# A change to a kernel

A Trainium2 kernel in Tile for eight cores. Each change is traced through the code before it is run; then its result is given, and at the end why.

## The inputs

From the reference program:

~~~python
kernel_name = 'mk_xattn_ffn_d1_seqx_r8_90b915'
~~~

The reference program's inputs, by name, type and shape, before any split over the cores:

~~~text
x: bfloat16 [2, 512, 128]
ctx_1024: bfloat16 [2, 77, 128]
L0_xattn_Wq: bfloat16 [128, 128]
L0_xattn_bq: bfloat16 [128]
L0_xattn_Wk: bfloat16 [128, 128]
L0_xattn_bk: bfloat16 [128]
L0_xattn_Wv: bfloat16 [128, 128]
L0_xattn_bv: bfloat16 [128]
L0_xattn_Wo: bfloat16 [128, 128]
L0_xattn_bo: bfloat16 [128]
L0_ffn_switch_w: bfloat16 [128, 8]
L0_ffn_switch_b: bfloat16 [8]
L0_ffn_w1: bfloat16 [8, 128, 512]
L0_ffn_b1: bfloat16 [8, 512]
L0_ffn_w2: bfloat16 [8, 512, 128]
L0_ffn_b2: bfloat16 [8, 128]
~~~

## The kernel

This version passes the check below.

~~~python
from concourse import mybir
import concourse.bass as bass
BF = mybir.dt.bfloat16
FH = mybir.dt.float16
FP = mybir.dt.float32
U32 = mybir.dt.uint32
OP = mybir.AluOpType
ACT = mybir.ActivationFunctionType
T = 128
D = 128
H = 16
SK = 77
KP = 80
HK = H * KP
NCH = HK // 128
E = 8
F = 512
NC4 = F // 128
XC = 138
C_EPS, C_LG, C_MN = 128, 129, 137
EPS = 1e-5
def input_shard_spec():
    return {
        "x": ("core_a", ("core_b", "hbm"), None),
        "ctx_1024": ("core_a", None, None),
    }
def kernel(tc, ins, outs):
    nc = tc.nc
    out = outs[0]
    V, S, G, PE = nc.vector, nc.scalar, nc.gpsimd, nc.tensor
    with (
        tc.sbuf_pool(name="sb", bufs=1) as sb,
        tc.tile_pool(name="ps", bufs=1, space=bass.MemoryType.PSUM) as ps,
    ):
        def pst(shape, tag, bufs, name):
            return ps.tile(shape, FP, tag=tag, bufs=bufs, name=name)
        x = sb.tile([T, D], BF, name="x")
        ctx = sb.tile([SK, D], BF, name="ctx")
        wq = sb.tile([D, D], BF, name="wq")
        wk = sb.tile([D, D], BF, name="wk")
        wv = sb.tile([D, D], BF, name="wv")
        wo = sb.tile([D, D], BF, name="wo")
        nc.sync.dma_start(out=x[:], in_=ins["x"][0])
        nc.scalar.dma_start(out=ctx[:], in_=ins["ctx_1024"][0])
        nc.sync.dma_start(out=wk[:], in_=ins["L0_xattn_Wk"][:, :])
        nc.scalar.dma_start(out=wq[:], in_=ins["L0_xattn_Wq"][:, :])
        nc.sync.dma_start(out=wv[:], in_=ins["L0_xattn_Wv"][:, :])
        nc.scalar.dma_start(out=wo[:], in_=ins["L0_xattn_Wo"][:, :])
        bq = sb.tile([D, 1], BF, name="bq")
        bk = sb.tile([D, 1], BF, name="bk")
        bv = sb.tile([D, 1], BF, name="bv")
        bo = sb.tile([D, 1], BF, name="bo")
        sw = sb.tile([D, E], BF, name="sw")
        sbr = sb.tile([1, E], BF, name="sbr")
        b1 = sb.tile([E, F], BF, name="b1")
        b2 = sb.tile([E, D], BF, name="b2")
        col = lambda n: ins[n][:].rearrange("(p o) -> p o", o=1)
        nc.gpsimd.dma_start(out=bk[:], in_=col("L0_xattn_bk"))
        nc.gpsimd.dma_start(out=sw[:], in_=ins["L0_ffn_switch_w"][:, :])
        nc.gpsimd.dma_start(out=bv[:], in_=col("L0_xattn_bv"))
        nc.gpsimd.dma_start(out=bq[:], in_=col("L0_xattn_bq"))
        nc.gpsimd.dma_start(out=bo[:], in_=col("L0_xattn_bo"))
        nc.gpsimd.dma_start(
            out=sbr[:], in_=ins["L0_ffn_switch_b"][:].rearrange("(o e) -> o e", o=1)
        )
        w1 = [sb.tile([D, 4, F], BF, name=f"w1_{i}") for i in range(2)]
        w2 = [sb.tile([128, 4, F], BF, name=f"w2_{i}") for i in range(2)]
        for i in range(2):
            nc.sync.dma_start(
                out=w1[i][:],
                in_=ins["L0_ffn_w1"][4 * i : 4 * i + 4].rearrange("e d f -> d e f"),
            )
            nc.sync.dma_start(
                out=w2[i][:].rearrange("p e (c d) -> p e c d", c=NC4),
                in_=ins["L0_ffn_w2"][4 * i : 4 * i + 4].rearrange(
                    "e (p c) d -> p e c d", c=NC4
                ),
            )
        nc.gpsimd.dma_start(out=b1[:], in_=ins["L0_ffn_b1"][:, :])
        nc.gpsimd.dma_start(out=b2[:], in_=ins["L0_ffn_b2"][:, :])
        ones = sb.tile([128, 128], FH, name="ones")
        V.memset(ones[:], 1.0)
        ident = sb.tile([128, 128], FH, name="ident")
        G.affine_select(
            out=ident[:], in_=ones[:], pattern=[[-1, 128]], compare_op=OP.is_equal,
            fill=0.0, base=0, channel_multiplier=1,
        )
        identb = sb.tile([128, 128], BF, name="identb")
        V.tensor_copy(identb[:], ident[:])
        rhsE = sb.tile([128, XC], FH, name="rhsE")
        V.memset(rhsE[:, C_EPS:C_EPS + 1], 0.0)
        V.memset(rhsE[:, C_MN:C_MN + 1], 1.0 / 128)
        V.tensor_scalar(rhsE[:, 0:D], ident[:], -1.0 / 128, None, OP.add)
        mask = sb.tile([128, H, KP], FH, name="mask")
        V.memset(mask[:], 1.0)
        G.affine_select(
            out=mask[:], in_=mask[:], pattern=[[-8, H], [0, KP]],
            compare_op=OP.is_ge, fill=0.0, base=0, channel_multiplier=1,
        )
        G.affine_select(
            out=mask[:], in_=mask[:], pattern=[[8, H], [0, KP]],
            compare_op=OP.is_ge, fill=0.0, base=7, channel_multiplier=-1,
        )
        oneh = sb.tile([E, E, 128], FH, name="oneh")
        V.memset(oneh[:], 1.0)
        G.affine_select(
            out=oneh[:], in_=oneh[:], pattern=[[-1, E], [0, 128]],
            compare_op=OP.is_equal, fill=0.0, base=0, channel_multiplier=1,
        )
        nhalf = sb.tile([128, 1], FP, name="nhalf")
        V.memset(nhalf[:], -0.5)
        ei = sb.tile([128, E], FP, name="ei")
        G.iota(ei[:], pattern=[[1, E]], base=0, channel_multiplier=0,
               allow_small_or_imprecise_dtypes=True)
        import numpy as np
        epsv = float(np.sqrt(np.float64(128 * EPS)))
        eh = float(np.float16(epsv))
        el = float(np.float16(epsv - eh))
        epc = sb.tile([1, 2], FH, name="epc")
        V.memset(epc[:, 0:1], eh)
        V.memset(epc[:, 1:2], el)
        def transp(src, n, name):
            p = pst([128, 128], "tr", 2, "p_" + name)
            PE.matmul(p[:, :n], lhsT=src, rhs=identb[:n, :n], start=True, stop=True)
            return p
        p = transp(ctx[:], SK, "ctx")
        ctxT = sb.tile([D, SK], BF, name="ctxT")
        V.tensor_copy(ctxT[:], p[:, :SK])
        p = transp(wk[:], D, "wk")
        wkT = sb.tile([D, D], BF, name="wkT")
        S.copy(wkT[:], p[:])
        p = transp(x[:], D, "x")
        xT = sb.tile([D, T], BF, name="xT")
        S.copy(xT[:], p[:])
        st = sb.tile([T, 6], FP, name="st")
        V.bn_stats(st[:], x[:])
        mv = sb.tile([T, 2], FP, name="mv")
        V.bn_aggr(mv[:], st[:])
        ve = sb.tile([T, 1], FP, name="ve")
        V.tensor_scalar(ve[:], mv[:, 1:2], EPS, None, OP.add)
        rs1 = sb.tile([T, 1], FP, name="rs1")
        G.tensor_tensor(rs1[:], ve[:], nhalf[:], OP.pow)
        pk = pst([128, 128], "tr", 2, "p_kT")
        PE.matmul(pk[:, :SK], lhsT=wkT[:], rhs=ctxT[:], start=True, stop=True)
        kT = sb.tile([D, KP], FH, name="kT")
        V.memset(kT[:], 0.0)
        S.activation(kT[:, :SK], pk[:, :SK], ACT.Identity, bias=bk[:])
        kTm = sb.tile([D, H, KP], FH, name="kTm")
        V.tensor_tensor(
            kTm[:], kT[:].unsqueeze(1).broadcast_to([D, H, KP]), mask[:], OP.mult
        )
        p = transp(wq[:], D, "wq")
        wqT = sb.tile([D, D], BF, name="wqT")
        S.copy(wqT[:], p[:])
        p = pst([128, 128], "tr", 2, "p_xc")
        PE.matmul(p[:], lhsT=rhsE[:, 0:D], rhs=xT[:], start=True, stop=True)
        xcT = sb.tile([D, T], FH, name="xcT")
        V.tensor_copy(xcT[:], p[:])
        p = pst([128, 128], "tr", 2, "p_qt")
        PE.matmul(p[:], lhsT=xcT[:], rhs=wqT[:], start=True, stop=True)
        qt = sb.tile([T, D], FH, name="qt")
        S.copy(qt[:], p[:])
        dg1 = sb.tile([T, T], FH, name="dg1")
        V.tensor_scalar(dg1[:], ident[:], rs1[:], None, OP.mult)
        p = pst([128, 128], "tr", 2, "p_q")
        PE.matmul(p[:], lhsT=qt[:], rhs=dg1[:], start=True, stop=True)
        qT = sb.tile([D, T], FH, name="qT")
        V.tensor_scalar(qT[:], p[:], bq[:], None, OP.add)
        at = sb.tile([128, NCH, T], FH, name="at")
        kflat = kTm[:].rearrange("p h k -> p (h k)")
        for g0, gn in ((0, 4), (4, 4), (8, 2)):
            sc = pst([128, 512], "big", 5, f"sc{g0}")
            for j in range(gn):
                c = g0 + j
                PE.matmul(
                    sc[:, j * T:(j + 1) * T], lhsT=kflat[:, c * 128:(c + 1) * 128],
                    rhs=qT[:], start=True, stop=True,
                )
            S.activation(
                at[:, g0:g0 + gn, :].rearrange("p c t -> p (c t)"), sc[:, :gn * T],
                ACT.Sigmoid, scale=float(1.0 / np.sqrt(8.0)),
            )
        p = transp(wv[:], D, "wv")
        wvT = sb.tile([D, D], BF, name="wvT")
        V.tensor_copy(wvT[:], p[:])
        pv = pst([128, 128], "tr", 2, "p_vT")
        PE.matmul(pv[:, :SK], lhsT=wvT[:], rhs=ctxT[:], start=True, stop=True)
        vT = sb.tile([D, KP], FH, name="vT")
        V.memset(vT[:], 0.0)
        V.tensor_scalar(vT[:, :SK], pv[:, :SK], bv[:], None, OP.add)
        vTm = sb.tile([D, H, KP], FH, name="vTm")
        V.tensor_tensor(
            vTm[:], vT[:].unsqueeze(1).broadcast_to([D, H, KP]), mask[:], OP.mult
        )
        p = pst([128, 128], "tr", 2, "p_csw")
        PE.matmul(p[:, :E], lhsT=rhsE[:, 0:D], rhs=sw[:], start=True, stop=True)
        V.tensor_copy(rhsE[:, C_LG:C_LG + E], p[:, :E])
        cswl = sb.tile([D, E], FH, name="cswl")
        V.tensor_tensor(cswl[:], p[:, :E], rhsE[:, C_LG:C_LG + E], OP.subtract)
        p = pst([128, XC], "tr", 2, "p_woE")
        PE.matmul(p[:], lhsT=wo[:], rhs=rhsE[:], start=True, stop=False)
        PE.matmul(p[:, C_LG:C_LG + E], lhsT=wo[:], rhs=cswl[:], start=False, stop=True)
        woE = sb.tile([D, XC], FH, name="woE")
        V.tensor_copy(woE[:], p[:])
        woL = sb.tile([D, E], FH, name="woL")
        V.tensor_tensor(
            woL[:], p[:, C_LG:C_LG + E], woE[:, C_LG:C_LG + E], OP.subtract
        )
        vo = sb.tile([128, NCH, XC], FH, name="vo")
        vflat = vTm[:].rearrange("p h k -> p (h k)")
        for gi, (g0, gn) in enumerate(((0, 3), (3, 3), (6, 3), (9, 1))):
            p = pst([128, 3, XC], "big", 5, f"p_vo{g0}")
            for j in range(gn):
                c = g0 + j
                PE.matmul(p[:, j, :], lhsT=vflat[:, c * 128:(c + 1) * 128],
                          rhs=woE[:], start=True, stop=False)
                PE.matmul(p[:, j, C_LG:C_LG + E],
                          lhsT=vflat[:, c * 128:(c + 1) * 128],
                          rhs=woL[:], start=False, stop=True)
            V.tensor_copy(vo[:, g0:g0 + gn, :], p[:, :gn, :])
        bob = sb.tile([D, T], BF, name="bob")
        V.tensor_copy(bob[:], bo[:].broadcast_to([D, T]))
        x1 = pst([T, XC], "x1", 1, "x1")
        lg = slice(C_LG, C_LG + E)
        PE.matmul(x1[:], lhsT=xT[:], rhs=rhsE[:], start=True, stop=False)
        PE.matmul(x1[:, lg], lhsT=xT[:], rhs=cswl[:], start=False, stop=False)
        PE.matmul(x1[:], lhsT=bob[:], rhs=rhsE[:], start=False, stop=False)
        PE.matmul(x1[:, lg], lhsT=bob[:], rhs=cswl[:], start=False, stop=False)
        for i in range(2):
            PE.matmul(x1[:, C_EPS:C_EPS + 1], lhsT=ones[0:1, :],
                      rhs=epc[:, i:i + 1], start=False, stop=False)
        for c in range(NCH):
            PE.matmul(x1[:], lhsT=at[:, c, :], rhs=vo[:, c, :],
                      start=False, stop=(c == NCH - 1))
        junk = sb.tile([T, D + 1], FP, name="junk")
        v2 = sb.tile([T, 1], FP, name="v2")
        S.activation(junk[:], x1[:, 0:D + 1], ACT.Square,
                     scale=float(1.0 / np.sqrt(128.0)), accum_out=v2[:])
        rs2 = sb.tile([T, 1], FP, name="rs2")
        G.tensor_tensor(rs2[:], v2[:], nhalf[:], OP.pow)
        x1f = sb.tile([T, D], BF, name="x1f")
        V.tensor_copy(x1f[:], x1[:, 0:D])
        dg2 = sb.tile([T, T], FH, name="dg2")
        V.tensor_scalar(dg2[:], ident[:], rs2[:], None, OP.mult)
        p = pst([128, 128], "big", 5, "p_xn2")
        PE.matmul(p[:], lhsT=x1f[:], rhs=dg2[:], start=True, stop=True)
        xn2T = sb.tile([D, T], BF, name="xn2T")
        V.tensor_copy(xn2T[:], p[:])
        psb = pst([T, E], "tr", 2, "p_sb")
        PE.matmul(psb[:], lhsT=ones[0:1, :], rhs=sbr[:], start=True, stop=True)
        sbb = sb.tile([T, E], FP, name="sbb")
        V.tensor_copy(sbb[:], psb[:])
        acc0 = sb.tile([T, D], FP, name="acc0")
        lgt = sb.tile([T, E], FP, name="lgt")
        V.scalar_tensor_tensor(lgt[:], x1[:, lg], rs2[:], sbb[:], OP.mult, OP.add)
        mx = sb.tile([T, E], FP, name="mx")
        V.max(mx[:], lgt[:])
        ix = sb.tile([T, E], U32, name="ix")
        V.max_index(ix[:], mx[:], lgt[:])
        ixf = sb.tile([T, 1], FP, name="ixf")
        V.tensor_copy(ixf[:], ix[:, 0:1])
        dl = sb.tile([T, E], FP, name="dl")
        V.tensor_scalar(dl[:], lgt[:], mx[:, 0:1], None, OP.subtract)
        th = sb.tile([T, E], FP, name="th")
        S.activation(th[:], dl[:], ACT.Tanh, scale=0.5)
        den = sb.tile([T, E], FP, name="den")
        V.tensor_scalar(den[:], th[:], -1.0, 1.0, OP.mult, OP.add)
        V.reciprocal(den[:], den[:])
        ex = sb.tile([T, E], FP, name="ex")
        sm = sb.tile([T, 1], FP, name="sm")
        V.scalar_tensor_tensor(ex[:], th[:], 1.0, den[:], OP.add, OP.mult,
                               accum_out=sm[:])
        pr = sb.tile([T, 1], FP, name="pr")
        V.reciprocal(pr[:], sm[:])
        wr = sb.tile([T, E], FP, name="wr")
        V.tensor_scalar(wr[:], ei[:], ixf[:], pr[:], OP.is_equal, OP.mult)
        mean = sb.tile([T, 1], FP, name="mean")
        V.tensor_copy(mean[:], x1[:, C_MN:C_MN + 1])
        V.tensor_scalar(acc0[:], x1[:, 0:D], mean[:], None, OP.add)
        acc = acc0
        res = sb.tile([T, D], BF, name="res")
        for e in range(E):
            z = pst([128, NC4, T], "big", 5, f"z{e}")
            for c in range(NC4):
                PE.matmul(z[:, c, :], lhsT=b1[:, c::NC4], rhs=oneh[:, e, :],
                          start=True, stop=False)
                PE.matmul(z[:, c, :], lhsT=w1[e // 4][:, e % 4, c::NC4], rhs=xn2T[:],
                          start=False, stop=True)
            h = sb.tile([128, NC4, T], BF, tag="h", bufs=3, name=f"h{e}")
            S.activation(h[:], z[:], ACT.Gelu_apprx_tanh)
            y = pst([T, D], "tr", 2, f"y{e}")
            PE.matmul(y[:], lhsT=oneh[:, e, :], rhs=b2[:], start=True, stop=False)
            for c in range(NC4):
                PE.matmul(y[:], lhsT=h[:, c, :],
                          rhs=w2[e // 4][:, e % 4, c * D:(c + 1) * D],
                          start=False, stop=(c == NC4 - 1))
            nxt = res if e == E - 1 else sb.tile([T, D], FP, tag="acc", bufs=3,
                                                 name=f"acc{e + 1}")
            V.scalar_tensor_tensor(nxt[:], y[:], wr[:, e:e + 1], acc[:],
                                   OP.mult, OP.add)
            acc = nxt
        every = sb.tile([T, 8, D], BF, name="every")
        with tc.collective(
            replica_groups=[list(range(8))], shared_outs=[every[:]], sems=1
        ) as cc:
            (recv,) = cc.sems
            inc = cc.remote_dma_broadcast_einops(
                every[:], res[:], remote_sem=recv, repeat="R p f -> S p R f"
            )
            cc.wait_inc(recv, inc, acquire=[every[:]])
        nc.sync.dma_start(
            out=out[:, :, :].rearrange("b (r p) d -> p (b r) d", p=T), in_=every[:]
        )
~~~

## The check

Each version is built for the chip and then run in the instruction-level simulator with its race detector on. The run must end, and the outputs must be finite and agree with the reference within bounds. A version can fail by a data race, a semaphore race, a deadlock, NaN or inf, wrong values, a read of memory that it has not written, or a refusal by the build. The simulator fills memory that was never written with NaN and refuses most reads of bytes that still belong to an earlier tile. Tile gives a tile its slot at its first write; tiles of one tag take their slots in the order in which the code first writes them, while other ready work may be reordered; a deadlock over slots is found when the kernel is built.

## Change 1, to the kernel above

~~~diff
--- before.py
+++ after.py
@@ -1,11 +1,21 @@
+import functools
+import numpy as np
 from concourse import mybir
 import concourse.bass as bass
+from concourse.kernels.custom_comms.operand import DstId, remote_transfer
+from concourse.libnrt import (
+    TRN2_NUM_CORES_PER_NODE,
+    PhysicalAddress,
+    get_dma_mask_from_physical,
+    logical_to_physical_core_id,
+)
 BF = mybir.dt.bfloat16
 FH = mybir.dt.float16
 FP = mybir.dt.float32
 U32 = mybir.dt.uint32
 OP = mybir.AluOpType
 ACT = mybir.ActivationFunctionType
+ENG = mybir.EngineType
 T = 128
 D = 128
 H = 16
@@ -19,295 +29,390 @@
 XC = 138
 C_EPS, C_LG, C_MN = 128, 129, 137
 EPS = 1e-5
+NODE = TRN2_NUM_CORES_PER_NODE
 def input_shard_spec():
     return {
         "x": ("core_a", ("core_b", "hbm"), None),
         "ctx_1024": ("core_a", None, None),
     }
+@functools.cache
+def plan(node_id_4):
+    phys = [
+        logical_to_physical_core_id(lg, node_id_4, trn_type="TRN2") for lg in range(NODE)
+    ]
+    prog = {}
+    for lg, ps in enumerate(phys):
+        pd = phys[lg - lg % 8]
+        prog[ps] = (lg % 8, pd, get_dma_mask_from_physical(ps, pd))
+    return tuple(prog[p] for p in range(NODE))
 def kernel(tc, ins, outs):
     nc = tc.nc
-    out = outs[0]
-    V, S, G, PE = nc.vector, nc.scalar, nc.gpsimd, nc.tensor
     with (
         tc.sbuf_pool(name="sb", bufs=1) as sb,
         tc.tile_pool(name="ps", bufs=1, space=bass.MemoryType.PSUM) as ps,
     ):
-        def pst(shape, tag, bufs, name):
-            return ps.tile(shape, FP, tag=tag, bufs=bufs, name=name)
-        x = sb.tile([T, D], BF, name="x")
-        ctx = sb.tile([SK, D], BF, name="ctx")
-        wq = sb.tile([D, D], BF, name="wq")
-        wk = sb.tile([D, D], BF, name="wk")
-        wv = sb.tile([D, D], BF, name="wv")
-        wo = sb.tile([D, D], BF, name="wo")
-        nc.sync.dma_start(out=x[:], in_=ins["x"][0])
-        nc.scalar.dma_start(out=ctx[:], in_=ins["ctx_1024"][0])
-        nc.sync.dma_start(out=wk[:], in_=ins["L0_xattn_Wk"][:, :])
-        nc.scalar.dma_start(out=wq[:], in_=ins["L0_xattn_Wq"][:, :])
-        nc.sync.dma_start(out=wv[:], in_=ins["L0_xattn_Wv"][:, :])
-        nc.scalar.dma_start(out=wo[:], in_=ins["L0_xattn_Wo"][:, :])
-        bq = sb.tile([D, 1], BF, name="bq")
-        bk = sb.tile([D, 1], BF, name="bk")
-        bv = sb.tile([D, 1], BF, name="bv")
-        bo = sb.tile([D, 1], BF, name="bo")
-        sw = sb.tile([D, E], BF, name="sw")
-        sbr = sb.tile([1, E], BF, name="sbr")
-        b1 = sb.tile([E, F], BF, name="b1")
-        b2 = sb.tile([E, D], BF, name="b2")
-        col = lambda n: ins[n][:].rearrange("(p o) -> p o", o=1)
-        nc.gpsimd.dma_start(out=bk[:], in_=col("L0_xattn_bk"))
-        nc.gpsimd.dma_start(out=sw[:], in_=ins["L0_ffn_switch_w"][:, :])
-        nc.gpsimd.dma_start(out=bv[:], in_=col("L0_xattn_bv"))
-        nc.gpsimd.dma_start(out=bq[:], in_=col("L0_xattn_bq"))
-        nc.gpsimd.dma_start(out=bo[:], in_=col("L0_xattn_bo"))
-        nc.gpsimd.dma_start(
-            out=sbr[:], in_=ins["L0_ffn_switch_b"][:].rearrange("(o e) -> o e", o=1)
-        )
-        w1 = [sb.tile([D, 4, F], BF, name=f"w1_{i}") for i in range(2)]
-        w2 = [sb.tile([128, 4, F], BF, name=f"w2_{i}") for i in range(2)]
-        for i in range(2):
-            nc.sync.dma_start(
-                out=w1[i][:],
-                in_=ins["L0_ffn_w1"][4 * i : 4 * i + 4].rearrange("e d f -> d e f"),
+        every = sb.tile([T, 7, D], BF, name="every")
+        with tc.manual_schedule(
+            engines={ENG.PE, ENG.Activation, ENG.DVE, ENG.Pool, ENG.SP}
+        ):
+            res = body(tc, nc, sb, ps, ins)
+        gather(tc, nc, sb, res, every, outs[0])
+def gather(tc, nc, sb, res, every, out):
+    same = plan(0) == plan(1)
+    rows = lambda b, r0, n: out[b, r0 * T:(r0 + n) * T, :].rearrange(
+        "(r p) d -> p r d", p=T
+    )
+    nc.sync.dma_start(out=rows(0, 0, 1), in_=res[:].unsqueeze(1))
+    with tc.collective(
+        replica_groups=[list(range(8))], shared_outs=[every[:]], sems=1
+    ) as cc:
+        for arm in tc.SwitchCoreId([ENG.Pool], n=NODE if same else 4 * NODE):
+            rank, dst, mask = plan(arm.node_id_4 & 1)[arm.pa.phys]
+            pa = PhysicalAddress.from_phys(dst)
+            if rank:
+                cc.remote_dma_fused([
+                    remote_transfer(
+                        dst_ids=[DstId(rid=pa.rid, pnc=pa.pnc)],
+                        dma_engine_mask=mask,
+                        remote_sem=cc.sems[0].sem,
+                        src=res[:],
+                        dst=every[:, rank - 1, :],
+                    )
+                ])
+            else:
+                cc.wait_entry_barrier(synchronizes=[every[:]])
+                total = 0
+                for m in plan(arm.node_id_4 & 1):
+                    if m[1] == arm.pa.phys and m[0]:
+                        total += bin(m[2]).count("1")
+                cc.wait_inc(cc.sems[0], total, acquire=[every[:]])
+    nc.sync.dma_start(out=rows(0, 1, 3), in_=every[:, 0:3, :])
+    nc.scalar.dma_start(out=rows(1, 0, 4), in_=every[:, 3:7, :])
+def body(tc, nc, sb, ps, ins):
+    V, S, G, PE, SP = nc.vector, nc.scalar, nc.gpsimd, nc.tensor, nc.sync
+    def pst(shape, tag, bufs, name):
+        return ps.tile(shape, FP, tag=tag, bufs=bufs, name=name)
+    def tr(name):
+        return pst([128, 128], "tr", 2, "p_" + name)
+    def tl(name, shape, dt=FH):
+        return sb.tile(shape, dt, name=name)
+    x = tl("x", [T, D], BF)
+    ctx = tl("ctx", [SK, D], BF)
+    wq = tl("wq", [D, D], BF)
+    wk = tl("wk", [D, D], BF)
+    wv = tl("wv", [D, D], BF)
+    wo = tl("wo", [D, D], BF)
+    bq = tl("bq", [D, 1], BF)
+    bk = tl("bk", [D, 1], BF)
+    bv = tl("bv", [D, 1], BF)
+    bo = tl("bo", [D, 1], BF)
+    sw = tl("sw", [D, E], BF)
+    sbb = tl("sbb", [T, E], BF)
+    b1p = tl("b1p", [128, 128], BF)
+    b2p = tl("b2p", [128, D], BF)
+    w1 = [tl(f"w1_{i}", [D, 2, F], BF) for i in range(4)]
+    w2 = [tl(f"w2_{i}", [128, 2, NC4, D], BF) for i in range(4)]
+    col = lambda n: ins[n][:].rearrange("(p o) -> p o", o=1)
+    SP.dma_start(out=x[:], in_=ins["x"][0])
+    SP.dma_start(out=ctx[:], in_=ins["ctx_1024"][0])
+    SP.dma_start(out=wk[:], in_=ins["L0_xattn_Wk"][:, :])
+    SP.dma_start(out=wq[:], in_=ins["L0_xattn_Wq"][:, :])
+    SP.dma_start(out=wv[:], in_=ins["L0_xattn_Wv"][:, :])
+    SP.dma_start(out=sw[:], in_=ins["L0_ffn_switch_w"][:, :])
+    SP.dma_start(out=wo[:], in_=ins["L0_xattn_Wo"][:, :])
+    for i in range(4):
+        SP.dma_start(
+            out=w1[i][:],
+            in_=ins["L0_ffn_w1"][2 * i:2 * i + 2].rearrange("e d f -> d e f"),
+        )
+        SP.dma_start(
+            out=w2[i][:],
+            in_=ins["L0_ffn_w2"][2 * i:2 * i + 2].rearrange(
+                "e (c p) d -> p e c d", p=128
+            ),
+        )
+    dum = tl("dum", [128, 1], FP)
+    ones = tl("ones", [128, 128])
+    ident = tl("ident", [128, 128])
+    hm = tl("hm", [128, H])
+    rhsE = tl("rhsE", [128, XC])
+    mask = tl("mask", [128, H, KP])
+    epc = tl("epc", [128, 2])
+    nhalf = tl("nhalf", [128, 1], FP)
+    ei = tl("ei", [128, E], FP)
+    kT = tl("kT", [D, KP])
+    vT = tl("vT", [D, KP])
+    wrp = tl("wrp", [128, 128])
+    epsv = float(np.sqrt(np.float64(128 * EPS)))
+    eh = float(np.float16(epsv))
+    el = float(np.float16(epsv - eh))
+    V.memset(ones[:], 1.0)
+    V.memset(dum[:], 0.0)
+    V.memset(hm[:], 1.0)
+    V.memset(epc[:, 0:1], eh)
+    V.memset(epc[:, 1:2], el)
+    V.memset(nhalf[:], -0.5)
+    V.memset(rhsE[:, C_EPS:C_EPS + 1], 0.0)
+    V.memset(rhsE[:, C_MN:C_MN + 1], 1.0 / 128)
+    V.memset(kT[:], 0.0)
+    V.memset(vT[:], 0.0)
+    V.memset(b1p[:], 0.0)
+    V.memset(b2p[:], 0.0)
+    V.memset(wrp[:], 0.0)
+    S.activation(dum[:], dum[:], ACT.Sigmoid)
+    G.affine_select(
+        out=ident[:], in_=ones[:], pattern=[[-1, 128]], compare_op=OP.is_equal,
+        fill=0.0, base=0, channel_multiplier=1,
+    )
+    G.affine_select(
+        out=hm[:], in_=hm[:], pattern=[[-8, H]], compare_op=OP.is_ge,
+        fill=0.0, base=0, channel_multiplier=1,
+    )
+    G.affine_select(
+        out=hm[:], in_=hm[:], pattern=[[8, H]], compare_op=OP.is_ge,
+        fill=0.0, base=7, channel_multiplier=-1,
+    )
+    G.dma_start(out=bk[:], in_=col("L0_xattn_bk"))
+    G.dma_start(out=bq[:], in_=col("L0_xattn_bq"))
+    G.dma_start(out=bv[:], in_=col("L0_xattn_bv"))
+    hh = H // 2
+    V.tensor_scalar(rhsE[:, 0:D], ident[:], -1.0 / 128, None, OP.add)
+    V.tensor_copy(mask[:, 0:hh, :], hm[:, 0:hh].unsqueeze(2).broadcast_to([128, hh, KP]))
+    S.copy(mask[:, hh:, :], hm[:, hh:].unsqueeze(2).broadcast_to([128, hh, KP]))
+    p_x, p_c = tr("x"), tr("ctx")
+    PE.matmul(p_x[:], lhsT=x[:], rhs=ident[:], start=True, stop=True)
+    PE.matmul(p_c[:, :SK], lhsT=ctx[:], rhs=ident[:SK, :SK], start=True, stop=True)
+    st = tl("st", [T, 6], FP)
+    V.bn_stats(st[:], x[:])
+    xT = tl("xT", [D, T], BF)
+    S.copy(xT[:], p_x[:])
+    mv = tl("mv", [T, 2], FP)
+    V.bn_aggr(mv[:], st[:])
+    ve = tl("ve", [T, 1], FP)
+    V.tensor_scalar(ve[:], mv[:, 1:2], EPS, None, OP.add)
+    ctxT = tl("ctxT", [D, SK], BF)
+    V.tensor_copy(ctxT[:], p_c[:, :SK])
+    rs1 = tl("rs1", [T, 1], FP)
+    G.tensor_tensor(rs1[:], ve[:], nhalf[:], OP.pow)
+    G.dma_start(out=bo[:], in_=col("L0_xattn_bo"))
+    G.affine_select(
+        out=epc[:], in_=epc[:], pattern=[[0, 2]], compare_op=OP.is_equal,
+        fill=0.0, base=0, channel_multiplier=1,
+    )
+    G.dma_start(
+        out=sbb[:],
+        in_=ins["L0_ffn_switch_b"][:].rearrange("(o e) -> o e", o=1).broadcast_to([T, E]),
+    )
+    G.dma_start(
+        out=b1p[0:32, :], in_=ins["L0_ffn_b1"][:, :].rearrange("e (c p) -> (e c) p", p=128)
+    )
+    G.dma_start(out=b2p[0:E, :], in_=ins["L0_ffn_b2"][:, :])
+    G.iota(ei[:], pattern=[[1, E]], base=0, channel_multiplier=0,
+           allow_small_or_imprecise_dtypes=True)
+    p_xc = tr("xc")
+    PE.matmul(p_xc[:], lhsT=rhsE[:, 0:D], rhs=xT[:], start=True, stop=True)
+    p_wk = tr("wk")
+    PE.matmul(p_wk[:], lhsT=wk[:], rhs=ident[:], start=True, stop=True)
+    xcT = tl("xcT", [D, T])
+    V.tensor_copy(xcT[:], p_xc[:])
+    wkT = tl("wkT", [D, D], BF)
+    S.copy(wkT[:], p_wk[:])
+    p_wq = tr("wq")
+    PE.matmul(p_wq[:], lhsT=wq[:], rhs=ident[:], start=True, stop=True)
+    p_k = tr("kT")
+    PE.matmul(p_k[:, :SK], lhsT=wkT[:], rhs=ctxT[:], start=True, stop=True)
+    wqT = tl("wqT", [D, D], BF)
+    S.copy(wqT[:], p_wq[:])
+    V.tensor_scalar(kT[:, :SK], p_k[:, :SK], bk[:], None, OP.add)
+    dg1 = tl("dg1", [T, T])
+    V.tensor_scalar(dg1[:], ident[:], rs1[:], None, OP.mult)
+    kTm = tl("kTm", [D, H, KP])
+    for h0, h1 in ((0, 8), (8, 16)):
+        V.tensor_tensor(
+            kTm[:, h0:h1, :], kT[:].unsqueeze(1).broadcast_to([D, h1 - h0, KP]),
+            mask[:, h0:h1, :], OP.mult,
+        )
+    p_wv = tr("wv")
+    PE.matmul(p_wv[:], lhsT=wv[:], rhs=ident[:], start=True, stop=True)
+    p_qt = tr("qt")
+    PE.matmul(p_qt[:], lhsT=xcT[:], rhs=wqT[:], start=True, stop=True)
+    wvT = tl("wvT", [D, D], BF)
+    S.copy(wvT[:], p_wv[:])
+    qt = tl("qt", [T, D])
+    S.copy(qt[:], p_qt[:])
+    p_v = tr("vT")
+    PE.matmul(p_v[:, :SK], lhsT=wvT[:], rhs=ctxT[:], start=True, stop=True)
+    p_q = tr("q")
+    PE.matmul(p_q[:], lhsT=qt[:], rhs=dg1[:], start=True, stop=True)
+    qT = tl("qT", [D, T])
+    S.activation(qT[:], p_q[:], ACT.Identity, bias=bq[:])
+    V.tensor_scalar(vT[:, :SK], p_v[:, :SK], bv[:], None, OP.add)
+    p_cs = tr("csw")
+    PE.matmul(p_cs[:, :E], lhsT=rhsE[:, 0:D], rhs=sw[:], start=True, stop=True)
+    V.tensor_copy(rhsE[:, C_LG:C_LG + E], p_cs[:, :E])
+    cswl = tl("cswl", [D, E])
+    V.tensor_tensor(cswl[:], p_cs[:, :E], rhsE[:, C_LG:C_LG + E], OP.subtract)
+    lg = slice(C_LG, C_LG + E)
+    kflat = kTm[:].rearrange("p h k -> p (h k)")
+    vTm = tl("vTm", [D, H, KP])
+    vflat = vTm[:].rearrange("p h k -> p (h k)")
+    at = tl("at", [128, NCH, T])
+    SG = ((0, 4), (4, 4), (8, 2))
+    sc = {}
+    def scores(g):
+        g0, gn = SG[g]
+        sc[g] = pst([128, 512], "big", 5, f"sc{g}")
+        for j in range(gn):
+            c = g0 + j
+            PE.matmul(
+                sc[g][:, j * T:(j + 1) * T], lhsT=kflat[:, c * 128:(c + 1) * 128],
+                rhs=qT[:], start=True, stop=True,
             )
-            nc.sync.dma_start(
-                out=w2[i][:].rearrange("p e (c d) -> p e c d", c=NC4),
-                in_=ins["L0_ffn_w2"][4 * i : 4 * i + 4].rearrange(
-                    "e (p c) d -> p e c d", c=NC4
-                ),
-            )
-        nc.gpsimd.dma_start(out=b1[:], in_=ins["L0_ffn_b1"][:, :])
-        nc.gpsimd.dma_start(out=b2[:], in_=ins["L0_ffn_b2"][:, :])
-        ones = sb.tile([128, 128], FH, name="ones")
-        V.memset(ones[:], 1.0)
-        ident = sb.tile([128, 128], FH, name="ident")
-        G.affine_select(
-            out=ident[:], in_=ones[:], pattern=[[-1, 128]], compare_op=OP.is_equal,
-            fill=0.0, base=0, channel_multiplier=1,
-        )
-        identb = sb.tile([128, 128], BF, name="identb")
-        V.tensor_copy(identb[:], ident[:])
-        rhsE = sb.tile([128, XC], FH, name="rhsE")
-        V.memset(rhsE[:, C_EPS:C_EPS + 1], 0.0)
-        V.memset(rhsE[:, C_MN:C_MN + 1], 1.0 / 128)
-        V.tensor_scalar(rhsE[:, 0:D], ident[:], -1.0 / 128, None, OP.add)
-        mask = sb.tile([128, H, KP], FH, name="mask")
-        V.memset(mask[:], 1.0)
-        G.affine_select(
-            out=mask[:], in_=mask[:], pattern=[[-8, H], [0, KP]],
-            compare_op=OP.is_ge, fill=0.0, base=0, channel_multiplier=1,
-        )
-        G.affine_select(
-            out=mask[:], in_=mask[:], pattern=[[8, H], [0, KP]],
-            compare_op=OP.is_ge, fill=0.0, base=7, channel_multiplier=-1,
-        )
-        oneh = sb.tile([E, E, 128], FH, name="oneh")
-        V.memset(oneh[:], 1.0)
-        G.affine_select(
-            out=oneh[:], in_=oneh[:], pattern=[[-1, E], [0, 128]],
-            compare_op=OP.is_equal, fill=0.0, base=0, channel_multiplier=1,
-        )
-        nhalf = sb.tile([128, 1], FP, name="nhalf")
-        V.memset(nhalf[:], -0.5)
-        ei = sb.tile([128, E], FP, name="ei")
-        G.iota(ei[:], pattern=[[1, E]], base=0, channel_multiplier=0,
-               allow_small_or_imprecise_dtypes=True)
-        import numpy as np
-        epsv = float(np.sqrt(np.float64(128 * EPS)))
-        eh = float(np.float16(epsv))
-        el = float(np.float16(epsv - eh))
-        epc = sb.tile([1, 2], FH, name="epc")
-        V.memset(epc[:, 0:1], eh)
-        V.memset(epc[:, 1:2], el)
-        def transp(src, n, name):
-            p = pst([128, 128], "tr", 2, "p_" + name)
-            PE.matmul(p[:, :n], lhsT=src, rhs=identb[:n, :n], start=True, stop=True)
-            return p
-        p = transp(ctx[:], SK, "ctx")
-        ctxT = sb.tile([D, SK], BF, name="ctxT")
-        V.tensor_copy(ctxT[:], p[:, :SK])
-        p = transp(wk[:], D, "wk")
-        wkT = sb.tile([D, D], BF, name="wkT")
-        S.copy(wkT[:], p[:])
-        p = transp(x[:], D, "x")
-        xT = sb.tile([D, T], BF, name="xT")
-        S.copy(xT[:], p[:])
-        st = sb.tile([T, 6], FP, name="st")
-        V.bn_stats(st[:], x[:])
-        mv = sb.tile([T, 2], FP, name="mv")
-        V.bn_aggr(mv[:], st[:])
-        ve = sb.tile([T, 1], FP, name="ve")
-        V.tensor_scalar(ve[:], mv[:, 1:2], EPS, None, OP.add)
-        rs1 = sb.tile([T, 1], FP, name="rs1")
-        G.tensor_tensor(rs1[:], ve[:], nhalf[:], OP.pow)
-        pk = pst([128, 128], "tr", 2, "p_kT")
-        PE.matmul(pk[:, :SK], lhsT=wkT[:], rhs=ctxT[:], start=True, stop=True)
-        kT = sb.tile([D, KP], FH, name="kT")
-        V.memset(kT[:], 0.0)
-        S.activation(kT[:, :SK], pk[:, :SK], ACT.Identity, bias=bk[:])
-        kTm = sb.tile([D, H, KP], FH, name="kTm")
+        S.activation(
+            at[:, g0:g0 + gn, :].rearrange("p c t -> p (c t)"), sc[g][:, :gn * T],
+            ACT.Sigmoid, scale=float(1.0 / np.sqrt(8.0)),
+        )
+    for h0, h1 in ((0, 8), (8, 16)):
         V.tensor_tensor(
-            kTm[:], kT[:].unsqueeze(1).broadcast_to([D, H, KP]), mask[:], OP.mult
-        )
-        p = transp(wq[:], D, "wq")
-        wqT = sb.tile([D, D], BF, name="wqT")
-        S.copy(wqT[:], p[:])
-        p = pst([128, 128], "tr", 2, "p_xc")
-        PE.matmul(p[:], lhsT=rhsE[:, 0:D], rhs=xT[:], start=True, stop=True)
-        xcT = sb.tile([D, T], FH, name="xcT")
-        V.tensor_copy(xcT[:], p[:])
-        p = pst([128, 128], "tr", 2, "p_qt")
-        PE.matmul(p[:], lhsT=xcT[:], rhs=wqT[:], start=True, stop=True)
-        qt = sb.tile([T, D], FH, name="qt")
-        S.copy(qt[:], p[:])
-        dg1 = sb.tile([T, T], FH, name="dg1")
-        V.tensor_scalar(dg1[:], ident[:], rs1[:], None, OP.mult)
-        p = pst([128, 128], "tr", 2, "p_q")
-        PE.matmul(p[:], lhsT=qt[:], rhs=dg1[:], start=True, stop=True)
-        qT = sb.tile([D, T], FH, name="qT")
-        V.tensor_scalar(qT[:], p[:], bq[:], None, OP.add)
-        at = sb.tile([128, NCH, T], FH, name="at")
-        kflat = kTm[:].rearrange("p h k -> p (h k)")
-        for g0, gn in ((0, 4), (4, 4), (8, 2)):
-            sc = pst([128, 512], "big", 5, f"sc{g0}")
-            for j in range(gn):
-                c = g0 + j
-                PE.matmul(
-                    sc[:, j * T:(j + 1) * T], lhsT=kflat[:, c * 128:(c + 1) * 128],
-                    rhs=qT[:], start=True, stop=True,
-                )
-            S.activation(
-                at[:, g0:g0 + gn, :].rearrange("p c t -> p (c t)"), sc[:, :gn * T],
-                ACT.Sigmoid, scale=float(1.0 / np.sqrt(8.0)),
-            )
-        p = transp(wv[:], D, "wv")
-        wvT = sb.tile([D, D], BF, name="wvT")
-        V.tensor_copy(wvT[:], p[:])
-        pv = pst([128, 128], "tr", 2, "p_vT")
-        PE.matmul(pv[:, :SK], lhsT=wvT[:], rhs=ctxT[:], start=True, stop=True)
-        vT = sb.tile([D, KP], FH, name="vT")
-        V.memset(vT[:], 0.0)
-        V.tensor_scalar(vT[:, :SK], pv[:, :SK], bv[:], None, OP.add)
-        vTm = sb.tile([D, H, KP], FH, name="vTm")
-        V.tensor_tensor(
-            vTm[:], vT[:].unsqueeze(1).broadcast_to([D, H, KP]), mask[:], OP.mult
-        )
-        p = pst([128, 128], "tr", 2, "p_csw")
-        PE.matmul(p[:, :E], lhsT=rhsE[:, 0:D], rhs=sw[:], start=True, stop=True)
-        V.tensor_copy(rhsE[:, C_LG:C_LG + E], p[:, :E])
-        cswl = sb.tile([D, E], FH, name="cswl")
-        V.tensor_tensor(cswl[:], p[:, :E], rhsE[:, C_LG:C_LG + E], OP.subtract)
-        p = pst([128, XC], "tr", 2, "p_woE")
-        PE.matmul(p[:], lhsT=wo[:], rhs=rhsE[:], start=True, stop=False)
-        PE.matmul(p[:, C_LG:C_LG + E], lhsT=wo[:], rhs=cswl[:], start=False, stop=True)
-        woE = sb.tile([D, XC], FH, name="woE")
-        V.tensor_copy(woE[:], p[:])
-        woL = sb.tile([D, E], FH, name="woL")
-        V.tensor_tensor(
-            woL[:], p[:, C_LG:C_LG + E], woE[:, C_LG:C_LG + E], OP.subtract
-        )
-        vo = sb.tile([128, NCH, XC], FH, name="vo")
-        vflat = vTm[:].rearrange("p h k -> p (h k)")
-        for gi, (g0, gn) in enumerate(((0, 3), (3, 3), (6, 3), (9, 1))):
-            p = pst([128, 3, XC], "big", 5, f"p_vo{g0}")
-            for j in range(gn):
-                c = g0 + j
-                PE.matmul(p[:, j, :], lhsT=vflat[:, c * 128:(c + 1) * 128],
-                          rhs=woE[:], start=True, stop=False)
-                PE.matmul(p[:, j, C_LG:C_LG + E],
-                          lhsT=vflat[:, c * 128:(c + 1) * 128],
-                          rhs=woL[:], start=False, stop=True)
+            vTm[:, h0:h1, :], vT[:].unsqueeze(1).broadcast_to([D, h1 - h0, KP]),
+            mask[:, h0:h1, :], OP.mult,
+        )
+    scores(0)
+    scores(1)
+    scores(2)
+    p_wo = pst([128, XC], "tr", 2, "p_woE")
+    PE.matmul(p_wo[:], lhsT=wo[:], rhs=rhsE[:], start=True, stop=False)
+    PE.matmul(p_wo[:, lg], lhsT=wo[:], rhs=cswl[:], start=False, stop=True)
+    woE = tl("woE", [D, XC])
+    V.tensor_copy(woE[:], p_wo[:])
+    woL = tl("woL", [D, E])
+    V.tensor_tensor(woL[:], p_wo[:, lg], woE[:, lg], OP.subtract)
+    bob = tl("bob", [D, T], BF)
+    V.tensor_copy(bob[:], bo[:].broadcast_to([D, T]))
+    x1 = pst([T, XC], "x1", 1, "x1")
+    PE.matmul(x1[:], lhsT=xT[:], rhs=rhsE[:], start=True, stop=False)
+    PE.matmul(x1[:, lg], lhsT=xT[:], rhs=cswl[:], start=False, stop=False)
+    for i in range(2):
+        PE.matmul(x1[:, C_EPS:C_EPS + 1], lhsT=ones[:], rhs=epc[:, i:i + 1],
+                  start=False, stop=False)
+    vo = tl("vo", [128, NCH, XC])
+    VG = ((0, 3), (3, 3), (6, 3), (9, 1))
+    for gi, (g0, gn) in enumerate(VG):
+        p = pst([128, 3, XC], "big", 5, f"p_vo{g0}")
+        for j in range(gn):
+            c = g0 + j
+            vch = vflat[:, c * 128:(c + 1) * 128]
+            PE.matmul(p[:, j, :], lhsT=vch, rhs=woE[:], start=True, stop=False)
+            PE.matmul(p[:, j, lg], lhsT=vch, rhs=woL[:], start=False, stop=True)
+        if gi < 2:
             V.tensor_copy(vo[:, g0:g0 + gn, :], p[:, :gn, :])
-        bob = sb.tile([D, T], BF, name="bob")
-        V.tensor_copy(bob[:], bo[:].broadcast_to([D, T]))
-        x1 = pst([T, XC], "x1", 1, "x1")
-        lg = slice(C_LG, C_LG + E)
-        PE.matmul(x1[:], lhsT=xT[:], rhs=rhsE[:], start=True, stop=False)
-        PE.matmul(x1[:, lg], lhsT=xT[:], rhs=cswl[:], start=False, stop=False)
-        PE.matmul(x1[:], lhsT=bob[:], rhs=rhsE[:], start=False, stop=False)
-        PE.matmul(x1[:, lg], lhsT=bob[:], rhs=cswl[:], start=False, stop=False)
-        for i in range(2):
-            PE.matmul(x1[:, C_EPS:C_EPS + 1], lhsT=ones[0:1, :],
-                      rhs=epc[:, i:i + 1], start=False, stop=False)
-        for c in range(NCH):
-            PE.matmul(x1[:], lhsT=at[:, c, :], rhs=vo[:, c, :],
-                      start=False, stop=(c == NCH - 1))
-        junk = sb.tile([T, D + 1], FP, name="junk")
-        v2 = sb.tile([T, 1], FP, name="v2")
-        S.activation(junk[:], x1[:, 0:D + 1], ACT.Square,
-                     scale=float(1.0 / np.sqrt(128.0)), accum_out=v2[:])
-        rs2 = sb.tile([T, 1], FP, name="rs2")
-        G.tensor_tensor(rs2[:], v2[:], nhalf[:], OP.pow)
-        x1f = sb.tile([T, D], BF, name="x1f")
-        V.tensor_copy(x1f[:], x1[:, 0:D])
-        dg2 = sb.tile([T, T], FH, name="dg2")
-        V.tensor_scalar(dg2[:], ident[:], rs2[:], None, OP.mult)
-        p = pst([128, 128], "big", 5, "p_xn2")
-        PE.matmul(p[:], lhsT=x1f[:], rhs=dg2[:], start=True, stop=True)
-        xn2T = sb.tile([D, T], BF, name="xn2T")
-        V.tensor_copy(xn2T[:], p[:])
-        psb = pst([T, E], "tr", 2, "p_sb")
-        PE.matmul(psb[:], lhsT=ones[0:1, :], rhs=sbr[:], start=True, stop=True)
-        sbb = sb.tile([T, E], FP, name="sbb")
-        V.tensor_copy(sbb[:], psb[:])
-        acc0 = sb.tile([T, D], FP, name="acc0")
-        lgt = sb.tile([T, E], FP, name="lgt")
-        V.scalar_tensor_tensor(lgt[:], x1[:, lg], rs2[:], sbb[:], OP.mult, OP.add)
-        mx = sb.tile([T, E], FP, name="mx")
-        V.max(mx[:], lgt[:])
-        ix = sb.tile([T, E], U32, name="ix")
-        V.max_index(ix[:], mx[:], lgt[:])
-        ixf = sb.tile([T, 1], FP, name="ixf")
-        V.tensor_copy(ixf[:], ix[:, 0:1])
-        dl = sb.tile([T, E], FP, name="dl")
-        V.tensor_scalar(dl[:], lgt[:], mx[:, 0:1], None, OP.subtract)
-        th = sb.tile([T, E], FP, name="th")
-        S.activation(th[:], dl[:], ACT.Tanh, scale=0.5)
-        den = sb.tile([T, E], FP, name="den")
-        V.tensor_scalar(den[:], th[:], -1.0, 1.0, OP.mult, OP.add)
-        V.reciprocal(den[:], den[:])
-        ex = sb.tile([T, E], FP, name="ex")
-        sm = sb.tile([T, 1], FP, name="sm")
-        V.scalar_tensor_tensor(ex[:], th[:], 1.0, den[:], OP.add, OP.mult,
-                               accum_out=sm[:])
-        pr = sb.tile([T, 1], FP, name="pr")
-        V.reciprocal(pr[:], sm[:])
-        wr = sb.tile([T, E], FP, name="wr")
-        V.tensor_scalar(wr[:], ei[:], ixf[:], pr[:], OP.is_equal, OP.mult)
-        mean = sb.tile([T, 1], FP, name="mean")
-        V.tensor_copy(mean[:], x1[:, C_MN:C_MN + 1])
-        V.tensor_scalar(acc0[:], x1[:, 0:D], mean[:], None, OP.add)
-        acc = acc0
-        res = sb.tile([T, D], BF, name="res")
-        for e in range(E):
-            z = pst([128, NC4, T], "big", 5, f"z{e}")
-            for c in range(NC4):
-                PE.matmul(z[:, c, :], lhsT=b1[:, c::NC4], rhs=oneh[:, e, :],
-                          start=True, stop=False)
-                PE.matmul(z[:, c, :], lhsT=w1[e // 4][:, e % 4, c::NC4], rhs=xn2T[:],
-                          start=False, stop=True)
-            h = sb.tile([128, NC4, T], BF, tag="h", bufs=3, name=f"h{e}")
-            S.activation(h[:], z[:], ACT.Gelu_apprx_tanh)
-            y = pst([T, D], "tr", 2, f"y{e}")
-            PE.matmul(y[:], lhsT=oneh[:, e, :], rhs=b2[:], start=True, stop=False)
-            for c in range(NC4):
-                PE.matmul(y[:], lhsT=h[:, c, :],
-                          rhs=w2[e // 4][:, e % 4, c * D:(c + 1) * D],
-                          start=False, stop=(c == NC4 - 1))
-            nxt = res if e == E - 1 else sb.tile([T, D], FP, tag="acc", bufs=3,
-                                                 name=f"acc{e + 1}")
-            V.scalar_tensor_tensor(nxt[:], y[:], wr[:, e:e + 1], acc[:],
-                                   OP.mult, OP.add)
-            acc = nxt
-        every = sb.tile([T, 8, D], BF, name="every")
-        with tc.collective(
-            replica_groups=[list(range(8))], shared_outs=[every[:]], sems=1
-        ) as cc:
-            (recv,) = cc.sems
-            inc = cc.remote_dma_broadcast_einops(
-                every[:], res[:], remote_sem=recv, repeat="R p f -> S p R f"
-            )
-            cc.wait_inc(recv, inc, acquire=[every[:]])
-        nc.sync.dma_start(
-            out=out[:, :, :].rearrange("b (r p) d -> p (b r) d", p=T), in_=every[:]
-        )
+        elif gi == 2:
+            S.copy(vo[:, g0:g0 + gn, :], p[:, :gn, :])
+        else:
+            V.tensor_copy(vo[:, g0:g0 + gn, :], p[:, :gn, :])
+    S.activation(dum[:], dum[:], ACT.Gelu_apprx_tanh)
+    PE.matmul(x1[:], lhsT=bob[:], rhs=rhsE[:], start=False, stop=False)
+    PE.matmul(x1[:, lg], lhsT=bob[:], rhs=cswl[:], start=False, stop=False)
+    order = (0, 1, 2, 3, 4, 5, 9, 6, 7, 8)
+    for c in order:
+        PE.matmul(x1[:], lhsT=at[:, c, :], rhs=vo[:, c, :],
+                  start=False, stop=(c == order[-1]))
+    zt = {}
+    def zbias(e):
+        z = pst([128, NC4, T], "big", 5, f"z{e}")
+        PE.matmul(
+            z[:], lhsT=b1p[:],
+            rhs=ident[:, 4 * e:4 * e + 4].unsqueeze(2).broadcast_to([128, NC4, T]),
+            start=True, stop=False,
+        )
+        zt[e] = z
+    for e in range(4):
+        zbias(e)
+    junk = tl("junk", [T, D + 1], FP)
+    v2 = tl("v2", [T, 1], FP)
+    S.activation(junk[:], x1[:, 0:D + 1], ACT.Square,
+                 scale=float(1.0 / np.sqrt(128.0)), accum_out=v2[:])
+    rs2 = tl("rs2", [T, 1], FP)
+    G.tensor_tensor(rs2[:], v2[:], nhalf[:], OP.pow)
+    x1f = tl("x1f", [T, D], BF)
+    V.tensor_copy(x1f[:], x1[:, 0:D])
+    mean = tl("mean", [T, 1], FP)
+    V.tensor_copy(mean[:], x1[:, C_MN:C_MN + 1])
+    rawl = tl("rawl", [T, E], FP)
+    V.tensor_copy(rawl[:], x1[:, lg])
+    dg2 = tl("dg2", [T, T])
+    V.tensor_scalar(dg2[:], ident[:], rs2[:], None, OP.mult)
+    p_xn = tr("xn2")
+    PE.matmul(p_xn[:], lhsT=x1f[:], rhs=dg2[:], start=True, stop=True)
+    xn2T = tl("xn2T", [D, T], BF)
+    V.tensor_copy(xn2T[:], p_xn[:])
+    lgt = tl("lgt", [T, E], FP)
+    V.scalar_tensor_tensor(lgt[:], rawl[:], rs2[:], sbb[:], OP.mult, OP.add)
+    mx = tl("mx", [T, E], FP)
+    V.max(mx[:], lgt[:])
+    dl = tl("dl", [T, E], FP)
+    V.tensor_scalar(dl[:], lgt[:], mx[:, 0:1], None, OP.subtract)
+    th = tl("th", [T, E], FP)
+    S.activation(th[:], dl[:], ACT.Tanh, scale=0.5)
+    ix = tl("ix", [T, E], U32)
+    V.max_index(ix[:], mx[:], lgt[:])
+    ixf = tl("ixf", [T, 1], FP)
+    V.tensor_copy(ixf[:], ix[:, 0:1])
+    acc0 = tl("acc0", [T, D], FP)
+    den = tl("den", [T, E], FP)
+    V.tensor_scalar(den[:], th[:], -1.0, 1.0, OP.mult, OP.add)
+    V.reciprocal(den[:], den[:])
+    ex = tl("ex", [T, E], FP)
+    sm = tl("sm", [T, 1], FP)
+    V.scalar_tensor_tensor(ex[:], th[:], 1.0, den[:], OP.add, OP.mult, accum_out=sm[:])
+    pr = tl("pr", [T, 1], FP)
+    V.reciprocal(pr[:], sm[:])
+    wr = tl("wr", [T, E], FP)
+    V.tensor_scalar(wr[:], ei[:], ixf[:], pr[:], OP.is_equal, OP.mult)
+    V.tensor_copy(wrp[:, 0:E], wr[:])
+    ht = {}
+    def up(e):
+        z = zt[e]
+        for c in range(NC4):
+            PE.matmul(z[:, c, :], lhsT=w1[e // 2][:, e % 2, c * 128:(c + 1) * 128],
+                      rhs=xn2T[:], start=False, stop=(c == NC4 - 1))
+        h = sb.tile([128, NC4, T], BF, tag="h", bufs=3, name=f"h{e}")
+        S.activation(h[:], z[:], ACT.Gelu_apprx_tanh)
+        ht[e] = h
+    acc = [acc0]
+    res = tl("res", [T, D], BF)
+    def down(e):
+        y = tr(f"y{e}")
+        for c in range(NC4):
+            PE.matmul(y[:], lhsT=ht[e][:, c, :], rhs=w2[e // 2][:, e % 2, c, :],
+                      start=(c == 0), stop=(c == NC4 - 1))
+        nxt = res if e == E - 1 else sb.tile([T, D], FP, tag="acc", bufs=3,
+                                             name=f"acc{e + 1}")
+        V.scalar_tensor_tensor(nxt[:], y[:], wr[:, e:e + 1], acc[0][:], OP.mult, OP.add)
+        acc[0] = nxt
+    up(0)
+    up(1)
+    up(2)
+    zbias(4)
+    up(3)
+    p_wr = tr("wrT")
+    PE.matmul(p_wr[:], lhsT=wrp[:], rhs=ident[:], start=True, stop=True)
+    wrT = tl("wrT", [128, T])
+    V.tensor_copy(wrT[:], p_wr[:])
+    zbias(5)
+    PE.matmul(x1[:, 0:D], lhsT=wrT[:], rhs=b2p[:], start=False, stop=True,
+              skip_group_check=True)
+    V.tensor_scalar(acc0[:], x1[:, 0:D], mean[:], None, OP.add)
+    down(0)
+    up(4)
+    down(1)
+    zbias(6)
+    up(5)
+    down(2)
+    zbias(7)
+    up(6)
+    down(3)
+    up(7)
+    for e in range(4, E):
+        down(e)
+    return res
~~~

### Trace

1. The diff, in order.
   - Imports and `plan`: per physical core a tuple (rank, root's physical id, DMA engine mask).
   - `kernel`: `every` shrinks to `[T, 7, D]`; the body moves under `tc.manual_schedule` for five engines.
   - `gather`: the broadcast becomes seven sends to rank 0, one semaphore, three output DMAs.
   - Loads: `w1`, `w2` become four tiles of two experts; `w2` rows become `(c p)`; `b1p`, `b2p` are padded; `sbb` is loaded by broadcast.
   - Constants: `identb` and `oneh` go; `hm`, `dum`, `wrp` and a 128-row `epc` come.
   - Attention: reordered over PSUM tags `tr` (2), `big` (5), `x1` (1).
   - FFN: bias by one matmul per `z`; b2 is added into `x1`; `up`, `down` and `zbias` interleave; `h` keeps 3 slots.

2. Does the hidden index still match? `z` chunk c uses `w1[...][:, e % 2, c * 128:(c + 1) * 128]`, so partition m is hidden unit 128c+m. `w2` is read with `"e (c p) d -> p e c d"`, so row p of chunk c is 128c+p. For e=5 both use tile 2, entry 1; for e=7 tile 3, entry 1. `b1p` row 4e+c holds `b1[e, 128c:128c+128]`, and `ident[:, 4 * e:4 * e + 4]` selects rows 4e to 4e+3 (28 to 31 at e=7). The output is 4×128 fp32, 2048 bytes, exactly one bank. The indices agree.

3. Do the accumulation bits of `z` hold? `zbias` has `start=True` over all 512 columns, and every `up` matmul has `start=False`. The Trainium skill's PSUM page says a first matmul clears bits over its bank and later ones add where the bit is set. Each `z` has its own bank, so no other start clears it. The last `stop` covers one quarter; that page says `last_mm` has no observable effect, and the copy to `h` comes through a dependency on all four writes.

4. Is reopening `x1` legal? `PE.matmul(x1[:, 0:D], lhsT=wrT[:], rhs=b2p[:], start=False, stop=True, skip_group_check=True)` follows the Square and the V reads. The bank still has its bits set: tag `x1` has one tile, and no second start goes there. Columns 0 to 127 gain the sum of wr[t,e]·b2[e]; `mean` and `rawl` were copied out before, and the norm has been taken. `acc0` is then x1 plus mean plus the weighted b2, which replaces the old b2 matmul inside each `y`. The rows of `wrp` and `b2p` beyond eight are zero from `V.memset`. The tracked write-after-read dependencies on `x1` order the matmul after its readers, even though Square and the V copies sit on other engines.

5. Are the padded operands written? `b1p` and `b2p` get their memsets first on V, and the G DMAs overwrite 32 and 8 rows. `epc` keeps only row 0 through its `is_equal` select, so `ones[:]` over K=128 gives eh and el once each. `hm` keeps 8h ≤ p ≤ 8h+7, which matches the old mask; V and S each broadcast half of it into `mask`. `kT` and `vT` columns 77 to 79 are zero from the early memsets. All are written before use.

6. Slots of `tr`. Order: x, ctx, xc, wk, wq, kT, wv, qt, vT, q, csw, woE, xn2, wrT, y0 to y7. `p_xc` needs the S copy of `p_x`; `p_wk` needs the V copy of `p_c`; `p_wv` needs `wqT` or the kT add; `p_qt` needs the kT add or `wvT`; `p_cs` needs the vT add or qT; `p_wo` needs qT. Each freeing instruction comes earlier in its engine's order. `y0` needs the xn2T copy and `y1` the wrT copy, both before `down` on V. No cycle.

7. Slots of `big`. sc0 to sc2, vo0 and vo3 fill five. vo6, vo9 and z0 to z4 take slots that sc0 to sc2 and the four vo tiles free. z5 waits for Gelu 0, z6 for Gelu 1, z7 for Gelu 2, and each stands earlier on S without depending on the waiting `zbias`. Five plus two plus one gives eight banks.

8. Slots of `h` are tighter: can `up(3)` stop everything? h0, h1, h2 fill three, and h3's Gelu is written before `down(0)`. S waits there for `down(0)` on PE. Between them PE runs `p_wr`, `zbias(5)` (Gelu 0 is done) and the x1 matmul; none needs h3. `wr` needs Tanh, which precedes Gelu 0 on S. So `down(0)` runs, h0 is freed and h3 goes on. In the middle, h4 waits for `down(1)`, which needs h1 and `y1`; at the end h7 waits for `down(4)`, which needs h4 and `y4`. With order kept per engine this closes; an order kept across engines would not, but the `engines={...}` argument names engine streams.

9. Other cross-engine order. V reaches `dg1` needing `rs1`, whose pow on G follows only selects and DMAs with early sources. V's `bob` needs the `bo` DMA, queued after that pow. `dum`'s Gelu on S follows the vo6 copy, which needs PE only. No engine waits on its own later work.

10. Operand legality. G touches only SBUF: `rs1`, `rs2`, the selects, the iota. fp16 `ident` beside bf16 weights mixes as `rhsE` and `xT` already do, and multiplying by 1.0 is exact. `sbb` is bf16 in a V op that computes in fp32. V takes at most one PSUM tensor per instruction, as in `cswl` and `woL`. Legal.

11. The gather on the root. Ranks 1 to 7 write `every[:, rank - 1, :]`, slots 0 to 6. Rank 0 runs `wait_entry_barrier`, sums the mask bits of the seven entries whose root is itself, then `wait_inc(..., acquire=[every[:]])`. One increment per engine in the mask fits the skill's DMA page, where each participating engine's last descriptor adds one. The wait asks for the full total, so no partial count passes. The bodies behind `remote_dma_fused` are left out. Root rows: `res` to row block 0 of batch 0, slots 0 to 2 to blocks 1 to 3, slots 3 to 6 to batch 1. These match the old `(b r)` order.

12. The other ranks: who writes their `every`? No one does; yet `rows(0, 1, 3)` and `rows(1, 0, 4)` run on every core. Ranks 1 to 7 thus copy unwritten bytes to their own outputs and also put their own `res` at block 0. If each core's output is compared, this yields NaN. Nothing printed says which core's output is taken. The root's result does not depend on those copies, since only `res` crosses between cores. This stays open.

13. Weighing. The arithmetic, slots, banks and root semaphore close. The remaining faults are possible ones: NaN in non-root outputs (step 12) ranks first, then a slot cycle on `h` if the schedule were total (step 8). The rank-specific arms point to an output taken from the root. The riskiest new access is the root's read of `every`, closed by `cc.wait_inc(cc.sems[0], total, acquire=[every[:]])`. The forecast is a pass, with step 12 as the main reserve.

Verdict before the run: it passes the check (chance of passing: 66 in 100).

### Result

The version read memory that it had not written, or went out of bounds.

~~~text
concourse.bass_interp.WorkerFailure: Worker process crashed during simulation: 2 (exit code 1), 7 (exit code 1)
Worker 2 raised RuntimeError: Attempt to read data for sbuf tensor every_100 (id: 6) accessed memory that's uninitialized
(The other workers' errors are in this exception's `raised`, and on stderr.)
~~~

## Trying a fix

Step 12 found this fault: workers 2 and 7 crashed, and worker 2's message names `every_100`, the tile that its two final output DMAs read. A repair must give `every` local bytes on all cores before the collective; one memset covers both DMAs.

~~~diff
--- before.py
+++ after.py
@@ -56,4 +56,5 @@
             engines={ENG.PE, ENG.Activation, ENG.DVE, ENG.Pool, ENG.SP}
         ):
+            nc.vector.memset(every[:], 0.0)
             res = body(tc, nc, sb, ps, ins)
         gather(tc, nc, sb, res, every, outs[0])
~~~

The memset writes all seven slots on every core, so the copies on ranks 1 to 7 read zeros, while the root's slots are overwritten by the peers. The new risk is a race between the root's memset and a remote write; naming `every` in `shared_outs` likely makes the root's readiness wait for the memset. A comparison of non-root outputs would still fail with wrong values. The root-only arms make that less likely. Chance of passing: 80 in 100.

The patched version passed the check.

The run confirms that `every` now holds bytes wherever it is read and that the check raises no race; it was not run on a chip. "A repair must give `every` local bytes on all cores" is too strong: only non-root cores need them, or the two final DMAs could run on the root alone, untested. The forecast's reliance on `shared_outs` guesses at left-out lines. The memset only quiets the check.

## Why change 1 failed

The deciding rule is the check's own, in its list of failures: a DMA's read of an SBUF tile that the version has not written fails, whether or not anyone uses the copy.

Before the change the repeated broadcast filled all eight slots of `every` on every core, so the output DMA there read written bytes.

The passing run shows that zeros are accepted on the other cores. Checker only, not run on a chip.

The trace in hindsight. Step 12 found the lines and then made the fault depend on a comparison: "If each core's output is compared, this yields NaN." The check as printed refuses the read itself, before any comparison, so the failure was certain on seven of eight cores.

Step 13 repeats the error by calling it a possible fault and naming the root's read as the riskiest access. Both DMAs stand after the `SwitchCoreId` loop, outside `if rank`, which showed it before the run.

Step 11 treats `wait_inc` as a wait in the root's arm. By default it executes nothing: it declares a count, and what is held on the root are the two later DMAs that read `every`.

The slot cycle on `h` kept in reserve in step 13 is not a fault: the patched version has the same `up` and `down` order, and it built and ran. The orders of first writes and the slot counts of steps 6 to 8 hold on a recount.

Step 4 says that the rows of `wrp` beyond eight are zero. The zeros are in its columns beyond eight, since `V.tensor_copy(wrp[:, 0:E], wr[:])` writes every row; they become the zero rows of `wrT`, so the step's sum is still right.

To carry over. When a broadcast that fills a buffer on every core becomes a gather to one root, check each read of that buffer on the cores that no longer receive. A DMA's read of unwritten SBUF bytes fails this check whether or not the copied output is compared.
